# Cross-attention with residual, layer norms and a ReLU feed-forward block

A Trainium2 kernel in raw Bass, and a series of changes to it. Each change is traced through the code, then its result is given.

The kernel normalises x, projects queries, keys and values for 4 batches of 16 heads, applies softmax attention, adds the output projection to x, and runs a ReLU feed-forward block between two further layer norms. The query, key and value projections and the scores use float32r high and low halves, so that each product is a sum of two or three matmuls accumulated in one PSUM bank. Heads are handled in 8 pairs per batch inside a hardware loop over `b` on ScalarE, VectorE, TensorE and the sync queue; in the loop scores, transposed probabilities and attention sums each have their own PSUM banks, while feed-forward pieces share `v_bank` with the value projections. Semaphores with counts derived from `b`, `p` and `i` order most hand-overs between engines in the loops, and four `credits` increments open the first round of bank and buffer reuse. The first units are prepared before the loop, and the last batch's feed-forward work follows it.

## The inputs

The reference program's inputs, by name, type and shape:

~~~text
x: float32 [4, 256, 128]
ctx_768: float32 [4, 512, 96]
L0_xattn_Wq: float32 [128, 1024]
L0_xattn_Wk: float32 [96, 1024]
L0_xattn_Wv: float32 [96, 1024]
L0_xattn_Wo: float32 [1024, 128]
L0_xattn_bo: float32 [128]
L0_ffn_router_w: float32 [8, 128]
L0_ffn_router_b: float32 [8]
L0_ffn_w1: float32 [8, 128, 512]
L0_ffn_b1: float32 [8, 512]
L0_ffn_w2: float32 [8, 512, 128]
L0_ffn_b2: float32 [8, 128]
L0_ffn_gamma: float32 [128]
L0_ffn_beta: float32 [128]
~~~

## The kernel

This version passes the check below.

~~~python
from contextlib import ExitStack
import concourse.bass as bass
from concourse import mybir
ALU = mybir.AluOpType
ACT = mybir.ActivationFunctionType
F32 = mybir.dt.float32
F32R = mybir.dt.float32r
AX_X = mybir.AxisListType.X
EPS = 1e-5
def xattn_ffn_kernel(nc, x, ctxT, Wq, Wk, Wv, Wo, bo, w1, b1T, w2, b2, gamma, beta, out):
    P = 128
    N, D = x.shape
    C, NKB = ctxT.shape
    INNER = Wq.shape[1]
    DH = 64
    H = INNER // DH
    F = w1.shape[1]
    B = 4
    NQ, NK = N // B, NKB // B
    PAIRS = H // 2
    UNITS = B * PAIRS
    QT, KT, TT = NQ // P, NK // P, NQ // P
    NT = N // P
    FC = F // P
    LN_GROUPS = ((0, 2), (2, 8))
    XT_GROUPS = ((0, 2), (2, 6), (6, 8))
    HALF = INNER // 2
    SCALE = DH ** -0.5
    assert D == P and NK == 512 and QT == 2 and KT == 4 and FC == 4 and PAIRS == 8 and C <= P
    with ExitStack() as ctx:
        def sb(name, shape, dt=F32):
            return ctx.enter_context(nc.sbuf_tensor(name, shape, dt))
        def bank(name):
            return ctx.enter_context(nc.psum_tensor(name, [P, 512], F32))
        def sem(name):
            return ctx.enter_context(nc.semaphore(name))
        x_sb = sb("x_sb", [P, NT, D])
        wq_sb = sb("wq_sb", [D, INNER])
        wk_sb = sb("wk_sb", [C, INNER])
        ctx_sb = sb("ctx_sb", [C, NKB])
        wv_sb = sb("wv_sb", [C, INNER])
        wo_sb = sb("wo_sb", [P, PAIRS, D])
        w1_sb = sb("w1_sb", [D, F])
        w2_sb = sb("w2_sb", [P, FC, D])
        b1_sb = sb("b1_sb", [P, FC])
        rows = sb("rows", [P, 4, D])
        bo_b, b2_b, gamma_b, beta_b = (rows[:, k, :] for k in range(4))
        ctx_hi, ctx_lo = sb("ctx_hi", [C, NKB], F32R), sb("ctx_lo", [C, NKB], F32R)
        wv_hi, wv_lo = sb("wv_hi", [C, INNER], F32R), sb("wv_lo", [C, INNER], F32R)
        wq_hi, wq_lo = sb("wq_hi", [D, INNER], F32R), sb("wq_lo", [D, INNER], F32R)
        wk_hi, wk_lo = sb("wk_hi", [C, INNER], F32R), sb("wk_lo", [C, INNER], F32R)
        xnT_hi, xnT_lo = sb("xnT_hi", [D, N], F32R), sb("xnT_lo", [D, N], F32R)
        q_hh = sb("q_hh", [P, 2, 2, NQ], F32R)
        k_hl = sb("k_hl", [P, 2, 2, NK], F32R)
        q_lo = sb("q_lo", [P, 2, NQ], F32R)
        cv_hi = [sb(f"cv_hi{h}", [C, NK], F32R) for h in range(2)]
        cv_lo = [sb(f"cv_lo{h}", [C, NK], F32R) for h in range(2)]
        ident = sb("ident", [P, P])
        xn = sb("xn", [P, NT, D])
        values = sb("values", [P, KT, INNER])
        probs = sb("probs", [P, 4, NK])
        probsT = sb("probsT", [P, 2, 2, KT, NQ])
        negmax = sb("negmax", [P, 2, 4])
        den = sb("den", [P, 2, 4])
        rden = sb("rden", [P, 2, 4])
        attnT = sb("attnT", [P, 2, NQ])
        neghalf, eps = sb("neghalf", [P, NT]), sb("eps", [P, NT])
        st1, mv1 = sb("st1", [P, NT, 6]), sb("mv1", [P, NT, 2])
        ve1, rs1 = sb("ve1", [P, NT]), sb("rs1", [P, NT])
        st2, mv2 = sb("st2", [P, TT, 6]), sb("mv2", [P, TT, 2])
        ve2, rs2 = sb("ve2", [P, TT]), sb("rs2", [P, TT])
        st3, mv3 = sb("st3", [P, TT, 6]), sb("mv3", [P, TT, 2])
        ve3, rs3 = sb("ve3", [P, TT]), sb("rs3", [P, TT])
        carrier2, carrier3 = sb("carrier2", [P, 1]), sb("carrier3", [P, 1])
        credits = sb("credits", [P, 4])
        xbo = sb("xbo", [P, NT, D])
        x2 = sb("x2", [P, TT, D])
        x2b = sb("x2b", [P, TT, D])
        t_sb = sb("t_sb", [P, TT, D])
        tb2 = sb("tb2", [P, TT, D])
        tT = sb("tT", [D, NQ])
        hid = sb("hid", [P, FC, NQ])
        y_sb = sb("y_sb", [P, TT, D])
        yg = sb("yg", [P, TT, D])
        out_sb = sb("out_sb", [P, NT, D])
        score_bank = [bank(f"score_bank{i}") for i in range(2)]
        ptr_bank = bank("ptr_bank")
        pv_bank = bank("pv_bank")
        q_bank, k_bank = bank("q_bank"), bank("k_bank")
        v_bank = bank("v_bank")
        last_ptr = (ptr_bank, q_bank, k_bank, score_bank[0])
        tail_bank = (*score_bank, q_bank, k_bank)
        wo_bank = bank("wo_bank")
        ld_x0, ld_x1, ld_wq, ld_wk, ld_wv = sem("ld_x0"), sem("ld_x1"), sem("ld_wq"), sem("ld_wk"), sem("ld_wv")
        ld_ctx0, ld_ctx1 = sem("ld_ctx0"), sem("ld_ctx1")
        ld_wo, ld_ffn, ld_rows = sem("ld_wo"), sem("ld_ffn"), sem("ld_rows")
        ld_cv = [sem("ld_cv0"), sem("ld_cv1")]
        consts_made = sem("consts_made")
        ctx_hi_made, ctx_lo_made = sem("ctx_hi_made"), sem("ctx_lo_made")
        ctx_rest = sem("ctx_rest")
        wk_hi_made, wk_lo_made = sem("wk_hi_made"), sem("wk_lo_made")
        wq_hi_made, wq_lo_made = sem("wq_hi_made"), sem("wq_lo_made")
        wv_hi_made, wv_lo_made = sem("wv_hi_made"), sem("wv_lo_made")
        w_rest = sem("w_rest")
        ln1_stats, ln1_aggr, ln1_eps, ln1_rstd = sem("ln1_stats"), sem("ln1_aggr"), sem("ln1_eps"), sem("ln1_rstd")
        xn_made, xT_done, xT_hi_made, xT_lo_made = sem("xn_made"), sem("xT_done"), sem("xT_hi_made"), sem("xT_lo_made")
        xbo_made = sem("xbo_made")
        q_done, q_hi_made, q_lo_made = sem("q_done"), sem("q_hi_made"), sem("q_lo_made")
        q_doubled = [sem("q_doubled0"), sem("q_doubled1")]
        k_done, k_hi_made, k_lo_made = sem("k_done"), sem("k_hi_made"), sem("k_lo_made")
        v_done, v_kept = sem("v_done"), sem("v_kept")
        scored, maxed, exped = sem("scored"), sem("maxed"), sem("exped")
        rden_made, normed, transposed = sem("rden_made"), sem("normed"), sem("transposed")
        ptr_kept = sem("ptr_kept")
        pv_done, attn_kept, wo_done = sem("pv_done"), sem("attn_kept"), sem("wo_done")
        ln2_stats, ln2_aggr, ln2_eps, ln2_rstd = (sem(s) for s in ("ln2_stats", "ln2_aggr", "ln2_eps", "ln2_rstd"))
        t_made, tb2_made = sem("t_made"), sem("tb2_made")
        ffn_done = sem("ffn_done")
        ffn_kept = sem("ffn_kept")
        y_made, ln3_stats, ln3_aggr, ln3_eps, ln3_rstd = (sem(s) for s in ("y_made", "ln3_stats", "ln3_aggr", "ln3_eps", "ln3_rstd"))
        wo_kept = sem("wo_kept")
        x2b_made, yg_made = sem("x2b_made"), sem("yg_made")
        out_made, stored = sem("out_made"), sem("stored")
        tail_hid = sem("tail_hid")
        tail_relu = [sem("tail_relu_act"), sem("tail_relu_dve")]
        def cols(b, n):
            return slice(b * n, b * n + n) if isinstance(b, int) else bass.ds(b * n, n)
        def after(b):
            return nc.s_assert_within(b + 1, 1, B - 1,
                                      skip_runtime_bounds_check_because="used only where b < B - 1")
        def before(b):
            return (b * (B - 1)) // B
        def when(eng, holds, cond, emit):
            if holds:
                emit()
            else:
                with eng.If(cond()):
                    emit()
        block = ctx.enter_context(nc.Block())
        @block.sync
        def _(sp):
            xt = x.rearrange("(t p) d -> p t d", p=P)
            sp.dma_start(x_sb[:, 0:TT, :], xt[:, 0:TT, :]).then_inc(ld_x0, 16)
            sp.dma_start(wk_sb[:, :], Wk).then_inc(ld_wk, 16)
            sp.dma_start(wv_sb[:, :], Wv).then_inc(ld_wv, 16)
            sp.dma_start(x_sb[:, TT:NT, :], xt[:, TT:NT, :]).then_inc(ld_x1, 16)
            sp.dma_start(ctx_sb[:, NK:NKB], ctxT[:, NK:NKB]).then_inc(ld_ctx1, 16)
            def double_queries(u, par):
                sp.wait_ge(q_hi_made, u + 1)
                for h in range(2):
                    src, dst = slice(h * DH, h * DH + DH), slice(DH - h * DH, P - h * DH)
                    sp.dma_start(q_hh[dst, par, h, :].bitcast(F32), q_hh[src, par, h, :].bitcast(F32)).then_inc(q_doubled[par], 16)
            def move_context(half, bb):
                for dst, src in ((cv_hi[half], ctx_hi), (cv_lo[half], ctx_lo)):
                    sp.dma_start(dst[:, :].bitcast(F32), src[:, cols(bb, NK)].bitcast(F32)).then_inc(ld_cv[half], 16)
            sp.wait_ge(ctx_hi_made, 1)
            sp.wait_ge(ctx_lo_made, 1)
            move_context(1, 0)
            double_queries(1, 1)
            sp.dma_start(wo_sb[:, :, :], Wo.rearrange("(q p) d -> p q d", p=P)).then_inc(ld_wo, 16)
            for k, row in enumerate((bo, b2, gamma, beta)):
                sp.dma_start(rows[:, k, :], row.partition_broadcast(P)).then_inc(ld_rows, 16)
            sp.dma_start(w1_sb[:, :], w1).then_inc(ld_ffn, 16)
            sp.dma_start(w2_sb[:, :, :], w2.rearrange("(c p) d -> p c d", p=P)).then_inc(ld_ffn, 16)
            sp.dma_start(b1_sb[:, :], b1T).then_inc(ld_ffn, 16)
            def store(fb):
                sp.dma_start(out[cols(fb, NQ), :].rearrange("(t p) d -> p t d", p=P),
                             out_sb[:, cols(fb, TT), :]).then_inc(stored, 16)
            with sp.Fori(0, B) as b:
                for p in range(PAIRS):
                    when(sp, p < PAIRS - 2, lambda: b < B - 1,
                         lambda: double_queries(b * PAIRS + p + 2, p % 2))
                    if p == 2:
                        with sp.If(b < B - 1):
                            sp.wait_ge(ctx_rest, b * 2 + 2)
                            sp.wait_ge(v_done, b * 8 + 4)
                            move_context(0, after(b))
                    if p == 4:
                        with sp.If(b < B - 1):
                            sp.wait_ge(v_done, b * 8 + 8)
                            move_context(1, after(b))
                    if p == 1:
                        with sp.If(b > 1):
                            sp.wait_ge(out_made, before(b) * TT + 1)
                            store(before(before(b)))
            sp.wait_ge(out_made, (B - 1) * TT + 1)
            store(B - 2)
            for t in range((B - 1) * TT, NT):
                sp.wait_ge(out_made, t + 2)
                sp.dma_start(out[t * P:t * P + P, :], out_sb[:, t, :]).then_inc(stored, 16)
            sp.wait_ge(stored, 16 * (B - 1 + TT))
        @block.gpsimd
        def _(pool):
            nc.gpsimd.memset(ident[:, :], 0.0).then_inc(consts_made, 1)
            nc.gpsimd.memset(neghalf[:, :], -0.5).then_inc(consts_made, 1)
            nc.gpsimd.memset(eps[:, :], EPS).then_inc(consts_made, 1)
            pool.wait_ge(consts_made, 3)
            nc.gpsimd.affine_select(out=ident[:, :], in_=ident[:, :], compare_op=ALU.not_equal, fill=1.0,
                                    base=0, pattern=[[-1, P]], channel_multiplier=1).then_inc(consts_made, 1)
            def rstd1(g):
                tiles = slice(*LN_GROUPS[g])
                pool.wait_ge(ln1_aggr, tiles.stop)
                nc.gpsimd.tensor_tensor(ve1[:, tiles], mv1[:, tiles, 1], eps[:, tiles], ALU.add).then_inc(ln1_eps, 1)
                pool.wait_ge(ln1_eps, g + 1)
                nc.gpsimd.tensor_tensor(rs1[:, tiles], ve1[:, tiles], neghalf[:, tiles], ALU.pow).then_inc(ln1_rstd, 1)
            def split(hi, lo, full, s_made, base):
                nc.gpsimd.tensor_copy(hi, full).then_inc(s_made, 1)
                pool.wait_ge(s_made, base + 1)
                nc.gpsimd.tensor_tensor(lo, full, hi.bitcast(F32), ALU.subtract).then_inc(s_made, 1)
            rstd1(0)
            rstd1(1)
            upper = slice(HALF, INNER)
            pool.wait_ge(ld_wv, 16)
            split(wv_hi[:, upper], wv_lo[:, upper], wv_sb[:, upper], w_rest, 0)
            pool.wait_ge(ld_wk, 16)
            split(wk_hi[:, upper], wk_lo[:, upper], wk_sb[:, upper], w_rest, 2)
            pool.wait_ge(ld_wq, 16)
            split(wq_hi[:, upper], wq_lo[:, upper], wq_sb[:, upper], w_rest, 4)
            pool.wait_ge(ld_ctx1, 16)
            for b in range(1, B):
                c = cols(b, NK)
                split(ctx_hi[:, c], ctx_lo[:, c], ctx_sb[:, c], ctx_rest, 2 * b - 2)
            pool.wait_ge(ld_rows, 4 * 16)
            pool.wait_ge(ld_x0, 16)
            pool.wait_ge(ld_x1, 16)
            nc.gpsimd.tensor_tensor(xbo[:, :, :], x_sb[:, :, :],
                                    bo_b.unsqueeze(1).to_broadcast([P, NT, D]), ALU.add).then_inc(xbo_made, 1)
            def per_tile(row):
                return row.unsqueeze(1).to_broadcast([P, TT, D])
            with pool.Fori(0, B) as b:
                pool.wait_ge(ln2_aggr, b * TT + TT)
                nc.gpsimd.tensor_tensor(ve2[:, :], mv2[:, :, 1], eps[:, 0:TT], ALU.add).then_inc(ln2_eps, 1)
                pool.wait_ge(ln2_eps, b + 1)
                nc.gpsimd.tensor_tensor(rs2[:, :], ve2[:, :], neghalf[:, 0:TT], ALU.pow).then_inc(ln2_rstd, 1)
                nc.gpsimd.tensor_tensor(x2b[:, :, :], x2[:, :, :], per_tile(beta_b), ALU.add).then_inc(x2b_made, 1)
                pool.wait_ge(t_made, b * TT + TT)
                nc.gpsimd.tensor_tensor(tb2[:, :, :], t_sb[:, :, :], per_tile(b2_b), ALU.add).then_inc(tb2_made, 1)
                pool.wait_ge(ln3_aggr, b * TT + TT)
                nc.gpsimd.tensor_tensor(ve3[:, :], mv3[:, :, 1], eps[:, 0:TT], ALU.add).then_inc(ln3_eps, 1)
                pool.wait_ge(ln3_eps, b + 1)
                nc.gpsimd.tensor_tensor(rs3[:, :], ve3[:, :], neghalf[:, 0:TT], ALU.pow).then_inc(ln3_rstd, 1)
        @block.scalar
        def _(act):
            act.dma_start(ctx_sb[:, 0:NK], ctxT[:, 0:NK]).then_inc(ld_ctx0, 16)
            act.dma_start(wq_sb[:, :], Wq).then_inc(ld_wq, 16)
            def keep_xT_hi(g, src):
                lo, hi = XT_GROUPS[g]
                act.wait_ge(xT_done, g + 1)
                nc.scalar.activation(xnT_hi[:, lo * P:hi * P], src[:, 0:(hi - lo) * P], ACT.Copy).then_inc(xT_hi_made, 1)
            def keep_q_hi(u, par, src=q_bank):
                act.wait_ge(q_done, u + 1)
                for h in range(2):
                    r = slice(h * DH, h * DH + DH)
                    ins = nc.scalar.activation(q_hh[r, par, h, :], src[r, 0:NQ], ACT.Copy, scale=SCALE)
                ins.then_inc(q_hi_made, 1)
            def keep_k_hi(u, par, src=k_bank):
                act.wait_ge(k_done, u + 1)
                for h in range(2):
                    r = slice(h * DH, h * DH + DH)
                    ins = nc.scalar.activation(k_hl[r, par, h, :], src[r, :], ACT.Copy)
                ins.then_inc(k_hi_made, 1)
            def keep_values(n, half, kt, src=v_bank):
                act.wait_ge(v_done, n + 1)
                nc.scalar.activation(values[:, kt, half * HALF:half * HALF + HALF], src[:, :],
                                     ACT.Copy).then_inc(v_kept, 1)
            def exp_tile(n, par, i):
                act.wait_ge(maxed, n + 1)
                nc.scalar.activation(probs[:, i, :], score_bank[i % 2][:, :], ACT.Exp, bias=negmax[:, par, i:i + 1],
                                     accum_out=den[:, par, i:i + 1]).then_inc(exped, 1)
            def keep_transposed(n, par, i, src=ptr_bank):
                h, qt = i // QT, i % QT
                act.wait_ge(transposed, n + 1)
                nc.scalar.activation(probsT[:, par, h, :, qt * P:qt * P + P],
                                     src[:, :].rearrange("k (t q) -> k t q", t=KT),
                                     ACT.Copy).then_inc(ptr_kept, 1)
            def keep_tT(fb):
                act.wait_ge(ffn_done, fb * 4 + 1)
                nc.scalar.activation(tT[:, :], v_bank[:, 0:NQ], ACT.Copy).then_inc(ffn_kept, 1)
            def keep_hidden(fb, k):
                act.wait_ge(ld_ffn, 3 * 16)
                act.wait_ge(ffn_done, fb * 4 + 2 + k)
                for j in range(2):
                    c = 2 * k + j
                    ins = nc.scalar.activation(hid[:, c, :], v_bank[:, j * NQ:j * NQ + NQ], ACT.Relu,
                                               bias=b1_sb[:, c:c + 1])
                ins.then_inc(ffn_kept, 1)
            def high_half(hi, full, s_loaded, s_made):
                act.wait_ge(s_loaded, 16)
                nc.scalar.activation(hi, full, ACT.Copy).then_inc(s_made, 1)
            high_half(ctx_hi[:, 0:NK], ctx_sb[:, 0:NK], ld_ctx0, ctx_hi_made)
            high_half(wk_hi[:, 0:HALF], wk_sb[:, 0:HALF], ld_wk, wk_hi_made)
            high_half(wq_hi[:, 0:HALF], wq_sb[:, 0:HALF], ld_wq, wq_hi_made)
            high_half(wv_hi[:, 0:HALF], wv_sb[:, 0:HALF], ld_wv, wv_hi_made)
            keep_k_hi(0, 0)
            keep_xT_hi(0, ptr_bank)
            keep_q_hi(0, 0)
            act.wait_ge(q_hi_made, 1)
            for h in range(2):
                r, across = slice(h * DH, h * DH + DH), slice(DH - h * DH, P - h * DH)
                ins = nc.scalar.activation(q_hh[across, 0, h, :], q_hh[r, 0, h, :].bitcast(F32), ACT.Copy)
            ins.then_inc(q_doubled[0], 32)
            keep_k_hi(1, 1, score_bank[1])
            keep_q_hi(1, 1, wo_bank)
            exp_tile(0, 0, 0)
            keep_values(0, 0, 0)
            exp_tile(1, 0, 1)
            keep_values(1, 0, 1, pv_bank)
            exp_tile(2, 0, 2)
            keep_values(2, 0, 2, ptr_bank)
            exp_tile(3, 0, 3)
            keep_values(3, 0, 3)
            keep_xT_hi(1, pv_bank)
            keep_xT_hi(2, wo_bank)
            with act.Fori(0, B) as b:
                def slot(p):
                    par, nxt = p % 2, (p + 1) % 2
                    n = b * (4 * PAIRS) + 4 * p
                    for i in range(4):
                        keep_transposed(n + i, par, i)
                        when(act, p < PAIRS - 1, lambda: b < B - 1, lambda: exp_tile(n + 4 + i, nxt, i))
                        if i == 0:
                            when(act, p < PAIRS - 2, lambda: b < B - 1,
                                 lambda: keep_q_hi(b * PAIRS + p + 2, par))
                        if i == 1:
                            when(act, p < PAIRS - 2, lambda: b < B - 1,
                                 lambda: keep_k_hi(b * PAIRS + p + 2, par))
                            if p == 3:
                                when(act, False, lambda: b > 0, lambda: keep_tT(before(b)))
                            if p in (4, 5):
                                when(act, False, lambda: b > 0, lambda: keep_hidden(before(b), p - 4))
                    when(act, p < 4, lambda: b < B - 1,
                         lambda: keep_values(b * 8 + 4 + p, 1 if p < 4 else 0, p % 4))
                for p in range(PAIRS):
                    when(act, p < PAIRS - 1, lambda: b < B - 1, lambda: slot(p))
            for i in range(4):
                keep_transposed(UNITS * 4 - 4 + i, 1, i, last_ptr[i])
            keep_tT(B - 1)
            for c in range(0, FC, 2):
                act.wait_ge(tail_hid, c + 1)
                nc.scalar.activation(hid[:, c, :], tail_bank[c][:, 0:NQ], ACT.Relu,
                                     bias=b1_sb[:, c:c + 1]).then_inc(tail_relu[0], 1)
        @block.vector
        def _(dve):
            def stats(st, mv, src, tiles, s_stats, s_aggr, base, carrier=None):
                for k, t in enumerate(tiles):
                    nc.vector.bn_stats(st[:, t, :], src[:, t, :]).then_inc(s_stats, 1)
                for k, t in enumerate(tiles):
                    if isinstance(base, int):
                        dve.wait_ge(s_stats, base + k + 1)
                    elif k == 0:
                        dve.wait_ge(s_stats, base + len(tiles))
                        nc.vector.memset(carrier[:, :], 0.0)
                    nc.vector.bn_aggr(mv[:, t, :], st[:, t, :]).then_inc(s_aggr, 1)
            def apply_norm(dst, src, mv, rs, t, s_made):
                nc.vector.tensor_scalar(dst[:, t, :], src[:, t, :], mv[:, t, 0:1], rs[:, t:t + 1],
                                        ALU.subtract, ALU.mult).then_inc(s_made, 1)
            def low_half(lo, full, hi, s_made):
                nc.vector.tensor_tensor(lo, full, hi.bitcast(F32), ALU.subtract).then_inc(s_made, 1)
            def keep_xT_lo(g, src):
                lo, hi = XT_GROUPS[g]
                dve.wait_ge(xT_hi_made, g + 1)
                low_half(xnT_lo[:, lo * P:hi * P], src[:, 0:(hi - lo) * P], xnT_hi[:, lo * P:hi * P], xT_lo_made)
            def keep_q_lo(u, par, src=q_bank):
                dve.wait_ge(q_hi_made, u + 1)
                for h in range(2):
                    r = slice(h * DH, h * DH + DH)
                    ins = nc.vector.scalar_tensor_tensor(out=q_lo[r, par, :], in0=src[r, 0:NQ], scalar=SCALE,
                                                         in1=q_hh[r, par, h, :].bitcast(F32),
                                                         op0=ALU.mult, op1=ALU.subtract)
                ins.then_inc(q_lo_made, 1)
            def keep_k_lo(u, par, src=k_bank):
                dve.wait_ge(k_hi_made, u + 1)
                for h in range(2):
                    r, across = slice(h * DH, h * DH + DH), slice(DH - h * DH, P - h * DH)
                    ins = nc.vector.tensor_tensor(k_hl[across, par, h, :], src[r, :],
                                                  k_hl[r, par, h, :].bitcast(F32), ALU.subtract)
                ins.then_inc(k_lo_made, 1)
            def row_max(n, par, i):
                dve.wait_ge(scored, n + 1)
                nc.vector.tensor_reduce(negmax[:, par, i:i + 1], score_bank[i % 2][:, :], AX_X, ALU.max,
                                        negate=True).then_inc(maxed, 1)
            def row_rden(n, par, i):
                dve.wait_ge(exped, n + 1)
                nc.vector.reciprocal(rden[:, par, i:i + 1], den[:, par, i:i + 1]).then_inc(rden_made, 1)
            def row_norm(n, par, i):
                dve.wait_ge(rden_made, n + 1)
                nc.vector.tensor_scalar(probs[:, i, :], probs[:, i, :], rden[:, par, i:i + 1], None,
                                        ALU.mult).then_inc(normed, 1)
            def keep_attn(u, par):
                dve.wait_ge(pv_done, u + 1)
                nc.vector.tensor_copy(attnT[:, par, :], pv_bank[:, 0:NQ]).then_inc(attn_kept, 1)
            def residual(fb):
                dve.wait_ge(wo_done, fb * PAIRS + PAIRS)
                dve.wait_ge(xbo_made, 1)
                dve.wait_ge(out_made, fb * TT + 1)
                xr = xbo[:, 2 * fb:2 * fb + TT, :] if isinstance(fb, int) else xbo[:, bass.ds(fb * TT, TT), :]
                nc.vector.tensor_tensor(x2[:, :, :], wo_bank[:, 0:NQ].rearrange("p (t d) -> p t d", t=TT), xr,
                                        ALU.add).then_inc(wo_kept, 1)
                dve.wait_ge(wo_kept, fb + 2)
                stats(st2, mv2, x2, range(TT), ln2_stats, ln2_aggr, fb * TT, carrier2)
            def norm2(fb):
                dve.wait_ge(ln2_rstd, fb + 1)
                for t in range(TT):
                    apply_norm(t_sb, x2, mv2, rs2, t, t_made)
            def finish_y(fb, done):
                dve.wait_ge(ffn_done, done)
                dve.wait_ge(tb2_made, fb + 1)
                nc.vector.tensor_tensor(y_sb[:, :, :], v_bank[:, 0:NQ].rearrange("p (t d) -> p t d", t=TT),
                                        tb2[:, :, :], ALU.add).then_inc(ffn_kept, 1)
            def y_stats(fb, kept):
                dve.wait_ge(ffn_kept, kept)
                stats(st3, mv3, y_sb, range(TT), ln3_stats, ln3_aggr, fb * TT, carrier3)
            def last_sum(fb):
                dve.wait_ge(ln3_rstd, fb + 1)
                for t in range(TT):
                    nc.vector.scalar_tensor_tensor(out=yg[:, t, :], in0=y_sb[:, t, :], scalar=mv3[:, t, 0:1],
                                                   in1=gamma_b, op0=ALU.subtract, op1=ALU.mult).then_inc(yg_made, 1)
                dve.wait_ge(x2b_made, fb + 1)
                for t in range(TT):
                    dve.wait_ge(yg_made, fb * TT + t + 1)
                    o = out_sb[:, fb * TT + t, :] if isinstance(fb, int) else \
                        out_sb[:, bass.ds(fb * TT + t, 1), :].rearrange("p t d -> p (t d)")
                    nc.vector.scalar_tensor_tensor(out=o, in0=yg[:, t, :], scalar=rs3[:, t:t + 1],
                                                   in1=x2b[:, t, :], op0=ALU.mult, op1=ALU.add).then_inc(out_made, 1)
            nc.vector.memset(credits[:, 0:1], 0.0).then_inc(ffn_kept, 4)
            nc.vector.memset(credits[:, 1:2], 0.0).then_inc(wo_kept, 1)
            nc.vector.memset(credits[:, 2:3], 0.0).then_inc(out_made, 1)
            nc.vector.memset(credits[:, 3:4], 0.0).then_inc(ptr_kept, 1)
            def stats1(g):
                stats(st1, mv1, x_sb, range(*LN_GROUPS[g]), ln1_stats, ln1_aggr, LN_GROUPS[g][0])
            def norm1(g):
                dve.wait_ge(ln1_rstd, g + 1)
                for t in range(*LN_GROUPS[g]):
                    apply_norm(xn, x_sb, mv1, rs1, t, xn_made)
            dve.wait_ge(ld_x0, 16)
            stats1(0)
            dve.wait_ge(ctx_hi_made, 1)
            low_half(ctx_lo[:, 0:NK], ctx_sb[:, 0:NK], ctx_hi[:, 0:NK], ctx_lo_made)
            dve.wait_ge(wk_hi_made, 1)
            low_half(wk_lo[:, 0:HALF], wk_sb[:, 0:HALF], wk_hi[:, 0:HALF], wk_lo_made)
            norm1(0)
            dve.wait_ge(wq_hi_made, 1)
            low_half(wq_lo[:, 0:HALF], wq_sb[:, 0:HALF], wq_hi[:, 0:HALF], wq_lo_made)
            dve.wait_ge(ld_x1, 16)
            stats1(1)
            keep_xT_lo(0, ptr_bank)
            keep_k_lo(0, 0)
            dve.wait_ge(wv_hi_made, 1)
            low_half(wv_lo[:, 0:HALF], wv_sb[:, 0:HALF], wv_hi[:, 0:HALF], wv_lo_made)
            keep_q_lo(0, 0)
            keep_k_lo(1, 1, score_bank[1])
            keep_q_lo(1, 1, wo_bank)
            row_max(0, 0, 0)
            row_rden(0, 0, 0)
            row_max(1, 0, 1)
            row_norm(0, 0, 0)
            row_rden(1, 0, 1)
            row_max(2, 0, 2)
            row_norm(1, 0, 1)
            norm1(1)
            row_rden(2, 0, 2)
            row_max(3, 0, 3)
            row_norm(2, 0, 2)
            keep_xT_lo(1, pv_bank)
            keep_xT_lo(2, wo_bank)
            with dve.Fori(0, B) as b:
                def slot(p):
                    par, nxt = p % 2, (p + 1) % 2
                    n = b * (4 * PAIRS) + 4 * p
                    for i in range(4):
                        if i == 0:
                            row_rden(n + 3, par, 3)
                        if i == 3:
                            when(dve, p > 0, lambda: b > 0, lambda: keep_attn(b * PAIRS + p - 1, nxt))
                        def sums_and_max():
                            if i:
                                row_rden(n + 4 + i - 1, nxt, i - 1)
                            row_max(n + 4 + i, nxt, i)
                        when(dve, p < PAIRS - 1, lambda: b < B - 1, sums_and_max)
                        if i == 1:
                            when(dve, p < PAIRS - 2, lambda: b < B - 1,
                                 lambda: keep_q_lo(b * PAIRS + p + 2, par))
                        if i == 2:
                            when(dve, p < PAIRS - 2, lambda: b < B - 1,
                                 lambda: keep_k_lo(b * PAIRS + p + 2, par))
                        if i == 0:
                            row_norm(n + 3, par, 3)
                        else:
                            when(dve, p < PAIRS - 1, lambda: b < B - 1,
                                 lambda: row_norm(n + 4 + i - 1, nxt, i - 1))
                        if i == 2 and p == 1:
                            when(dve, False, lambda: b > 0, lambda: residual(before(b)))
                        if i == 0 and p == 2:
                            when(dve, False, lambda: b > 0, lambda: norm2(before(b)))
                        if i == 2 and p == 6:
                            when(dve, False, lambda: b > 0, lambda: finish_y(before(b), before(b) * 4 + 4))
                        if i == 3 and p == 6:
                            when(dve, False, lambda: b > 0, lambda: y_stats(before(b), before(b) * 4 + 8))
                        if i == 1 and p == 7:
                            when(dve, False, lambda: b > 0, lambda: last_sum(before(b)))
                for p in range(PAIRS):
                    when(dve, p < PAIRS - 1, lambda: b < B - 1, lambda: slot(p))
            row_rden(UNITS * 4 - 1, 1, 3)
            row_norm(UNITS * 4 - 1, 1, 3)
            keep_attn(UNITS - 2, 0)
            last_sum(B - 2)
            keep_attn(UNITS - 1, 1)
            residual(B - 1)
            norm2(B - 1)
            for c in range(1, FC, 2):
                dve.wait_ge(tail_hid, c + 1)
                nc.vector.tensor_scalar(hid[:, c, :], tail_bank[c][:, 0:NQ], b1_sb[:, c:c + 1], 0.0,
                                        ALU.add, ALU.max).then_inc(tail_relu[1], 1)
            finish_y(B - 1, (B - 1) * 4 + 2)
            y_stats(B - 1, B * 4 + 2)
            last_sum(B - 1)
        @block.tensor
        def _(pe):
            def three(dst, w, m, start=True):
                (w_hi, w_lo), (m_hi, m_lo) = w, m
                nc.tensor.matmul(dst, w_hi, m_hi, start=start, stop=False)
                nc.tensor.matmul(dst, w_hi, m_lo, start=False, stop=False)
                return nc.tensor.matmul(dst, w_lo, m_hi, start=False, stop=True)
            def transpose_x(g, dst):
                lo, hi = XT_GROUPS[g]
                pe.wait_ge(xn_made, hi)
                for t in range(lo, hi):
                    ins = nc.tensor.transpose(dst[:, (t - lo) * P:(t - lo) * P + P], xn[:, t, :], ident[:, :])
                ins.then_inc(xT_done, 1)
            def project_q(p, bb, dst=q_bank):
                c = slice(p * P, p * P + P)
                three(dst[:, 0:NQ], (wq_hi[:, c], wq_lo[:, c]),
                      (xnT_hi[:, cols(bb, NQ)], xnT_lo[:, cols(bb, NQ)])).then_inc(q_done, 1)
            def project_k(p, bb, dst=k_bank):
                c = slice(p * P, p * P + P)
                three(dst[:, :], (wk_hi[:, c], wk_lo[:, c]),
                      (ctx_hi[:, cols(bb, NK)], ctx_lo[:, cols(bb, NK)])).then_inc(k_done, 1)
            def value_piece(chi, clo, half, kt, dst=v_bank):
                k, c = slice(kt * P, kt * P + P), slice(half * HALF, half * HALF + HALF)
                three(dst[:, :], (chi[:, k], clo[:, k]), (wv_hi[:, c], wv_lo[:, c])).then_inc(v_done, 1)
            def score(par, i):
                h, qt = i // QT, i % QT
                q, r = slice(qt * P, qt * P + P), slice(h * DH, h * DH + DH)
                nc.tensor.matmul(score_bank[i % 2][:, :], q_hh[:, par, h, q], k_hl[:, par, h, :], start=True, stop=False)
                nc.tensor.matmul(score_bank[i % 2][:, :], q_lo[r, par, q], k_hl[r, par, h, :],
                                 start=False, stop=True).then_inc(scored, 1)
            def transpose_probs(i, dst=ptr_bank):
                for kt in range(KT):
                    ins = nc.tensor.transpose(dst[:, kt * P:kt * P + P], probs[:, i, kt * P:kt * P + P],
                                              ident[:, :])
                ins.then_inc(transposed, 1)
            def times_values(p, par, key_tiles):
                for kt in key_tiles:
                    for h in range(2):
                        c = (2 * p + h) * DH
                        ins = nc.tensor.matmul(pv_bank[h * DH:h * DH + DH, 0:NQ], values[:, kt, c:c + DH],
                                               probsT[:, par, h, kt, :], start=(kt == 0), stop=(kt == KT - 1))
                if kt == KT - 1:
                    ins.then_inc(pv_done, 1)
            def out_project(p, par):
                for t in range(TT):
                    ins = nc.tensor.matmul(wo_bank[:, t * D:t * D + D], attnT[:, par, t * P:t * P + P],
                                           wo_sb[:, p, :], start=(p == 0 and t == 0), stop=(p == PAIRS - 1),
                                           skip_group_check=True)
                ins.then_inc(wo_done, 1)
            def ffn_piece(k, fb):
                if k == 0:
                    pe.wait_ge(t_made, fb * TT + TT)
                    for t in range(TT):
                        ins = nc.tensor.transpose(v_bank[:, t * P:t * P + P], t_sb[:, t, :], ident[:, :])
                elif k < 3:
                    pe.wait_ge(ffn_kept, fb * 4 + 4 + k)
                    for j in range(2):
                        c = 2 * (k - 1) + j
                        ins = nc.tensor.matmul(v_bank[:, j * NQ:j * NQ + NQ], w1_sb[:, c * P:c * P + P], tT[:, :],
                                               start=True, stop=True)
                else:
                    pe.wait_ge(ffn_kept, fb * 4 + 4 + 3)
                    for t in range(TT):
                        for c in range(FC):
                            ins = nc.tensor.matmul(v_bank[:, t * D:t * D + D], hid[:, c, t * P:t * P + P],
                                                   w2_sb[:, c, :], start=(c == 0), stop=(c == FC - 1))
                ins.then_inc(ffn_done, 1)
            pe.wait_ge(ctx_lo_made, 1)
            pe.wait_ge(wk_lo_made, 1)
            project_k(0, 0)
            pe.wait_ge(consts_made, 4)
            transpose_x(0, ptr_bank)
            project_k(1, 0, score_bank[1])
            pe.wait_ge(wq_lo_made, 1)
            pe.wait_ge(xT_lo_made, 1)
            project_q(0, 0)
            project_q(1, 0, wo_bank)
            pe.wait_ge(wv_lo_made, 1)
            value_piece(ctx_hi, ctx_lo, 0, 0)
            pe.wait_ge(q_lo_made, 1)
            pe.wait_ge(k_lo_made, 1)
            pe.wait_ge(q_doubled[0], 32)
            score(0, 0)
            value_piece(ctx_hi, ctx_lo, 0, 1, pv_bank)
            pe.wait_ge(k_lo_made, 2)
            score(0, 1)
            value_piece(ctx_hi, ctx_lo, 0, 2, ptr_bank)
            pe.wait_ge(exped, 1)
            score(0, 2)
            pe.wait_ge(exped, 2)
            score(0, 3)
            pe.wait_ge(v_kept, 2)
            value_piece(ctx_hi, ctx_lo, 0, 3)
            transpose_x(1, pv_bank)
            pe.wait_ge(q_lo_made, 2)
            transpose_x(2, wo_bank)
            pe.wait_ge(v_kept, 3)
            with pe.Fori(0, B) as b:
                def slot(p):
                    par, nxt = p % 2, (p + 1) % 2
                    u = b * PAIRS + p
                    n = b * (4 * PAIRS) + 4 * p
                    for i in range(4):
                        def next_score():
                            pe.wait_ge(exped, n + i + 3)
                            if i == 0:
                                pe.wait_ge(q_lo_made, u + 2)
                                pe.wait_ge(k_lo_made, u + 2)
                                pe.wait_ge(q_doubled[nxt], b * (32 * PAIRS // 2) + 32 * ((p + 1) // 2 + 1))
                            score(nxt, i)
                        when(pe, p < PAIRS - 1, lambda: b < B - 1, next_score)
                        pe.wait_ge(normed, n + i + 1)
                        pe.wait_ge(ptr_kept, n + i + 1)
                        transpose_probs(i)
                        if i == 0:
                            def next_queries():
                                if p == 2:
                                    pe.wait_ge(w_rest, 6)
                                project_q((p + 2) % PAIRS, b if p < PAIRS - 2 else after(b))
                            when(pe, p < PAIRS - 2, lambda: b < B - 1, next_queries)
                            def out_project_before():
                                pe.wait_ge(attn_kept, before(b) * PAIRS + PAIRS - 1 if p == 0 else u - 1)
                                if p == 2:
                                    pe.wait_ge(wo_kept, b + 1)
                                out_project((p - 2) % PAIRS, par)
                            when(pe, p > 1, lambda: b > 0, out_project_before)
                            def prev_values():
                                if p == 1:
                                    pe.wait_ge(xT_lo_made, len(XT_GROUPS))
                                    pe.wait_ge(ld_wo, 16)
                                    pe.wait_ge(ld_ffn, 3 * 16)
                                if p in (1, 5):
                                    pe.wait_ge(v_kept, b * 8 + 4 + p - 1)
                                times_values((p - 1) % PAIRS, nxt, range(0, KT // 2))
                            when(pe, p > 0, lambda: b > 0, prev_values)
                        if i == 1:
                            def next_keys():
                                if p == 6:
                                    pe.wait_ge(ctx_rest, b * 2 + 2)
                                project_k((p + 2) % PAIRS, b if p < PAIRS - 2 else after(b))
                            when(pe, p < PAIRS - 2, lambda: b < B - 1, next_keys)
                            def next_ffn_piece():
                                when(pe, p < 5, lambda: b < B - 1, lambda: pe.wait_ge(v_kept, b * 8 + 4 + p))
                                ffn_piece(p - 3, before(b))
                            if 3 <= p <= 6:
                                when(pe, False, lambda: b > 0, next_ffn_piece)
                        if i == 2:
                            when(pe, p > 0, lambda: b > 0,
                                 lambda: times_values((p - 1) % PAIRS, nxt, range(KT // 2, KT)))
                        if i == 3:
                            def next_value_piece():
                                pe.wait_ge(v_kept, b * 8 + 4 + p)
                                if 3 <= p <= 6:
                                    pe.wait_ge(ffn_kept, b * 4 + p - 2)
                                if p == 0:
                                    pe.wait_ge(w_rest, 2)
                                half = 1 if p < 4 else 0
                                pe.wait_ge(ld_cv[half], (b + 1) * 32)
                                value_piece(cv_hi[half], cv_lo[half], half, p % 4)
                            when(pe, p < 4, lambda: b < B - 1, next_value_piece)
                for p in range(PAIRS):
                    when(pe, p < PAIRS - 1, lambda: b < B - 1, lambda: slot(p))
            pe.wait_ge(ptr_kept, UNITS * 4 - 3)
            for i in range(4):
                if i == 3:
                    pe.wait_ge(attn_kept, UNITS - 2)
                    out_project(PAIRS - 3, 1)
                    times_values(PAIRS - 2, 0, range(KT))
                pe.wait_ge(normed, UNITS * 4 - 3 + i)
                transpose_probs(i, last_ptr[i])
            pe.wait_ge(attn_kept, UNITS - 1)
            out_project(PAIRS - 2, 0)
            pe.wait_ge(ptr_kept, UNITS * 4 + 1)
            times_values(PAIRS - 1, 1, range(KT))
            pe.wait_ge(attn_kept, UNITS)
            out_project(PAIRS - 1, 1)
            ffn_piece(0, B - 1)
            pe.wait_ge(ffn_kept, B * 4 + 1)
            for c in range(FC):
                nc.tensor.matmul(tail_bank[c][:, 0:NQ], w1_sb[:, c * P:c * P + P], tT[:, :],
                                 start=True, stop=True).then_inc(tail_hid, 1)
            for c in range(FC):
                pe.wait_ge(tail_relu[c % 2], c // 2 + 1)
                for t in range(TT):
                    ins = nc.tensor.matmul(v_bank[:, t * D:t * D + D], hid[:, c, t * P:t * P + P], w2_sb[:, c, :],
                                           start=(c == 0 and t == 0), stop=(c == FC - 1), skip_group_check=True)
            ins.then_inc(ffn_done, 1)
def kernel(x, ctx_768, L0_xattn_Wq, L0_xattn_Wk, L0_xattn_Wv, L0_xattn_Wo, L0_xattn_bo,
           L0_ffn_router_w, L0_ffn_router_b, L0_ffn_w1, L0_ffn_b1, L0_ffn_w2, L0_ffn_b2,
           L0_ffn_gamma, L0_ffn_beta):
    import numpy as np
    import concourse.bacc as bacc
    from concourse.bass_utils import run_bass_kernel_spmd
    B, NQ, D = x.shape
    C = ctx_768.shape[2]
    P = 128
    arrays = {
        "x": np.asarray(x).reshape(B * NQ, D),
        "ctxT": np.asarray(ctx_768).transpose(2, 0, 1).reshape(C, -1),
        "Wq": np.asarray(L0_xattn_Wq),
        "Wk": np.asarray(L0_xattn_Wk),
        "Wv": np.asarray(L0_xattn_Wv),
        "Wo": np.asarray(L0_xattn_Wo),
        "bo": np.asarray(L0_xattn_bo),
        "w1": np.asarray(L0_ffn_w1)[0],
        "b1T": np.asarray(L0_ffn_b1)[0].reshape(-1, P).T,
        "w2": np.asarray(L0_ffn_w2)[0],
        "b2": np.asarray(L0_ffn_b2)[0],
        "gamma": np.asarray(L0_ffn_gamma),
        "beta": np.asarray(L0_ffn_beta),
    }
    arrays = {f"in_{k}": np.ascontiguousarray(v) for k, v in arrays.items()}
    nc = bacc.Bacc("TRN2", target_bir_lowering=False, num_devices=1)
    args = [nc.dram_tensor(k, v.shape, mybir.dt.from_np(v.dtype), kind="ExternalInput").ap()
            for k, v in arrays.items()]
    args.append(nc.dram_tensor("out", (B * NQ, D), F32, kind="ExternalOutput").ap())
    xattn_ffn_kernel(nc, *args)
    r = run_bass_kernel_spmd(nc, [arrays], core_ids=[0])
    return r.results[0]["out"].reshape(B, NQ, D)
~~~

## The check

Each version is built for the chip and then run in the instruction-level simulator with its race detector on. The run must end, and the outputs must be finite and agree with the reference within bounds. A version can fail by a data race (a PSUM bank conflict among them), a semaphore race, a deadlock, NaN or inf, wrong values, a read of memory that it has not written, or a refusal by the build. The simulator fills memory that was never written with NaN and refuses most reads of bytes that still belong to an earlier tile.

## Change 1, to the kernel above

~~~diff
--- before.py
+++ after.py
@@ -88,7 +88,6 @@
         pv_bank = bank("pv_bank")
         q_bank, k_bank = bank("q_bank"), bank("k_bank")
         v_bank = bank("v_bank")
-        last_ptr = (ptr_bank, q_bank, k_bank, score_bank[0])
         tail_bank = (*score_bank, q_bank, k_bank)
         wo_bank = bank("wo_bank")
         ld_x0, ld_x1, ld_wq, ld_wk, ld_wv = sem("ld_x0"), sem("ld_x1"), sem("ld_wq"), sem("ld_wk"), sem("ld_wv")
@@ -267,11 +266,11 @@
                 act.wait_ge(maxed, n + 1)
                 nc.scalar.activation(probs[:, i, :], score_bank[i % 2][:, :], ACT.Exp, bias=negmax[:, par, i:i + 1],
                                      accum_out=den[:, par, i:i + 1]).then_inc(exped, 1)
-            def keep_transposed(n, par, i, src=ptr_bank):
+            def keep_transposed(n, par, i):
                 h, qt = i // QT, i % QT
                 act.wait_ge(transposed, n + 1)
                 nc.scalar.activation(probsT[:, par, h, :, qt * P:qt * P + P],
-                                     src[:, :].rearrange("k (t q) -> k t q", t=KT),
+                                     ptr_bank[:, :].rearrange("k (t q) -> k t q", t=KT),
                                      ACT.Copy).then_inc(ptr_kept, 1)
             def keep_tT(fb):
                 act.wait_ge(ffn_done, fb * 4 + 1)
@@ -294,10 +293,9 @@
             keep_k_hi(0, 0)
             keep_xT_hi(0, ptr_bank)
             keep_q_hi(0, 0)
-            act.wait_ge(q_hi_made, 1)
             for h in range(2):
                 r, across = slice(h * DH, h * DH + DH), slice(DH - h * DH, P - h * DH)
-                ins = nc.scalar.activation(q_hh[across, 0, h, :], q_hh[r, 0, h, :].bitcast(F32), ACT.Copy)
+                ins = nc.scalar.activation(q_hh[across, 0, h, :], q_bank[r, 0:NQ], ACT.Copy, scale=SCALE)
             ins.then_inc(q_doubled[0], 32)
             keep_k_hi(1, 1, score_bank[1])
             keep_q_hi(1, 1, wo_bank)
@@ -312,7 +310,7 @@
             keep_xT_hi(1, pv_bank)
             keep_xT_hi(2, wo_bank)
             with act.Fori(0, B) as b:
-                def slot(p):
+                for p in range(PAIRS):
                     par, nxt = p % 2, (p + 1) % 2
                     n = b * (4 * PAIRS) + 4 * p
                     for i in range(4):
@@ -330,10 +328,6 @@
                                 when(act, False, lambda: b > 0, lambda: keep_hidden(before(b), p - 4))
                     when(act, p < 4, lambda: b < B - 1,
                          lambda: keep_values(b * 8 + 4 + p, 1 if p < 4 else 0, p % 4))
-                for p in range(PAIRS):
-                    when(act, p < PAIRS - 1, lambda: b < B - 1, lambda: slot(p))
-            for i in range(4):
-                keep_transposed(UNITS * 4 - 4 + i, 1, i, last_ptr[i])
             keep_tT(B - 1)
             for c in range(0, FC, 2):
                 act.wait_ge(tail_hid, c + 1)
@@ -441,8 +435,6 @@
             norm1(0)
             dve.wait_ge(wq_hi_made, 1)
             low_half(wq_lo[:, 0:HALF], wq_sb[:, 0:HALF], wq_hi[:, 0:HALF], wq_lo_made)
-            dve.wait_ge(ld_x1, 16)
-            stats1(1)
             keep_xT_lo(0, ptr_bank)
             keep_k_lo(0, 0)
             dve.wait_ge(wv_hi_made, 1)
@@ -451,6 +443,8 @@
             keep_k_lo(1, 1, score_bank[1])
             keep_q_lo(1, 1, wo_bank)
             row_max(0, 0, 0)
+            dve.wait_ge(ld_x1, 16)
+            stats1(1)
             row_rden(0, 0, 0)
             row_max(1, 0, 1)
             row_norm(0, 0, 0)
@@ -464,7 +458,7 @@
             keep_xT_lo(1, pv_bank)
             keep_xT_lo(2, wo_bank)
             with dve.Fori(0, B) as b:
-                def slot(p):
+                for p in range(PAIRS):
                     par, nxt = p % 2, (p + 1) % 2
                     n = b * (4 * PAIRS) + 4 * p
                     for i in range(4):
@@ -498,12 +492,6 @@
                             when(dve, False, lambda: b > 0, lambda: y_stats(before(b), before(b) * 4 + 8))
                         if i == 1 and p == 7:
                             when(dve, False, lambda: b > 0, lambda: last_sum(before(b)))
-                for p in range(PAIRS):
-                    when(dve, p < PAIRS - 1, lambda: b < B - 1, lambda: slot(p))
-            row_rden(UNITS * 4 - 1, 1, 3)
-            row_norm(UNITS * 4 - 1, 1, 3)
-            keep_attn(UNITS - 2, 0)
-            last_sum(B - 2)
             keep_attn(UNITS - 1, 1)
             residual(B - 1)
             norm2(B - 1)
@@ -544,9 +532,9 @@
                 nc.tensor.matmul(score_bank[i % 2][:, :], q_hh[:, par, h, q], k_hl[:, par, h, :], start=True, stop=False)
                 nc.tensor.matmul(score_bank[i % 2][:, :], q_lo[r, par, q], k_hl[r, par, h, :],
                                  start=False, stop=True).then_inc(scored, 1)
-            def transpose_probs(i, dst=ptr_bank):
+            def transpose_probs(i):
                 for kt in range(KT):
-                    ins = nc.tensor.transpose(dst[:, kt * P:kt * P + P], probs[:, i, kt * P:kt * P + P],
+                    ins = nc.tensor.transpose(ptr_bank[:, kt * P:kt * P + P], probs[:, i, kt * P:kt * P + P],
                                               ident[:, :])
                 ins.then_inc(transposed, 1)
             def times_values(p, par, key_tiles):
@@ -612,7 +600,7 @@
             transpose_x(2, wo_bank)
             pe.wait_ge(v_kept, 3)
             with pe.Fori(0, B) as b:
-                def slot(p):
+                for p in range(PAIRS):
                     par, nxt = p % 2, (p + 1) % 2
                     u = b * PAIRS + p
                     n = b * (4 * PAIRS) + 4 * p
@@ -674,19 +662,9 @@
                                 pe.wait_ge(ld_cv[half], (b + 1) * 32)
                                 value_piece(cv_hi[half], cv_lo[half], half, p % 4)
                             when(pe, p < 4, lambda: b < B - 1, next_value_piece)
-                for p in range(PAIRS):
-                    when(pe, p < PAIRS - 1, lambda: b < B - 1, lambda: slot(p))
-            pe.wait_ge(ptr_kept, UNITS * 4 - 3)
-            for i in range(4):
-                if i == 3:
-                    pe.wait_ge(attn_kept, UNITS - 2)
-                    out_project(PAIRS - 3, 1)
-                    times_values(PAIRS - 2, 0, range(KT))
-                pe.wait_ge(normed, UNITS * 4 - 3 + i)
-                transpose_probs(i, last_ptr[i])
+            pe.wait_ge(ptr_kept, UNITS * 4 + 1)
             pe.wait_ge(attn_kept, UNITS - 1)
             out_project(PAIRS - 2, 0)
-            pe.wait_ge(ptr_kept, UNITS * 4 + 1)
             times_values(PAIRS - 1, 1, range(KT))
             pe.wait_ge(attn_kept, UNITS)
             out_project(PAIRS - 1, 1)
~~~

The change runs pair 7 of the last `b` inside the loops on ScalarE, VectorE and TensorE in place of the separate `last_ptr` tail, moves `stats1(1)` after `row_max(0, 0, 0)`, and doubles the first queries from `q_bank`. Two things are to be checked: whether `q_bank` still holds unit 0 when ScalarE reads it again, and whether every wait in the last `slot` is met.

`project_q(0, 0)` fills `q_bank`, and TensorE's next write there is `project_q` for pair 2 inside the loop, behind `pe.wait_ge(q_doubled[0], 32)`. The second ScalarE read therefore still finds unit 0. In the last pair `n` is 124: `normed` reaches 3 + 124 + 1 = 128, `ptr_kept` reaches 1 + 128 = 129 = `UNITS * 4 + 1`, and `attn_kept` reaches 31 and then 32, so those waits are met.

What decides is the other reader of `q_bank`. The last activation of `keep_q_hi(0, 0)` raises `q_hi_made` to 1, and `keep_q_lo(0, 0)` on VectorE waits for that alone before reading `src[r, 0:NQ]` from `q_bank`. The doubling activations come after that increment on ScalarE and signal only `q_doubled[0]`, which TensorE awaits. Every ScalarE count VectorE has awaited by then was raised before the doubling.

Both engines can thus read `q_bank` rows 0 to 63 together. The Trainium skill's PSUM page says two engines on one bank and quadrant collide, reads included.

Verdict: it fails with a data race.

Result: the version failed with a data race.

~~~text
PsumBankConflict: PSUM bank conflict (core 0): DVE READ(q_bank) and the earlier Activation READ(q_bank) both use PSUM bank 4, partitions 0-31, and nothing orders them: the earlier instruction is Activation instruction #12 and engine DVE is only synchronized with Activation instructions through #11. Two engines may not access one 2048-byte PSUM bank within the same 32-partition quadrant at the same time, reads included and whether or not their bytes overlap (here partitions 0-63 on Activation and 0-63 on DVE): the bank is one single-ported RAM per partition and the hardware does not arbitrate. On trn2 the NEFF runs to completion and NRT reports TRAINIUM_NC_ERROR_TYPE_PSUM_COLLISION (NRT_EXEC_COMPLETED_WITH_ERR, code 1004), a colliding read can return corrupted data and a colliding Activation or DVE write is mostly dropped; measured for every pairing of a PE write, an Activation read or write and a DVE read or write in one block, clean across quadrants and across banks. Order the two with a semaphore wait, or put them on different banks. (neuron-cc's scheduler fences such pairs, in a pass concourse does not run; Tile serializes the accesses to each PSUM bank.)
[cut]
~~~

## Change 2, to the kernel above

~~~diff
--- before.py
+++ after.py
@@ -488,6 +488,15 @@
                         else:
                             when(dve, p < PAIRS - 1, lambda: b < B - 1,
                                  lambda: row_norm(n + 4 + i - 1, nxt, i - 1))
+                        if i == 3 and p == 0:
+                            def other_stats():
+                                dve.wait_ge(ld_x1, 16)
+                                stats1(1)
+                            when(dve, False, lambda: b < 1, other_stats)
+                        if i == 0 and p == 2:
+                            when(dve, False, lambda: b < 1, lambda: norm1(1))
+                        if i == 2 and p in (2, 3):
+                            when(dve, False, lambda: b < 1, lambda: keep_xT_lo(p - 1, v_bank))
                         if i == 2 and p == 1:
                             when(dve, False, lambda: b > 0, lambda: residual(before(b)))
                         if i == 0 and p == 2:
~~~

The change adds to the VectorE loop, under `b < 1`, calls of `stats1(1)`, `norm1(1)` and `keep_xT_lo(p - 1, v_bank)`, and leaves the calls before the loop in place. Two things are to be checked: whether `v_bank` holds the transposed `xn` tiles when `keep_xT_lo` reads it, and whether the waits on `ln1_stats` and `ln1_rstd` order the accesses of the added calls.

TensorE puts the transposed `xn` tiles elsewhere: `transpose_x(1, pv_bank)` and `transpose_x(2, wo_bank)`. In `b` = 0, `v_bank` receives value pieces from `value_piece`. At `p` = 2, `keep_xT_lo(p - 1, v_bank)` would subtract `xnT_hi` from projected values and spoil `xnT_lo`. That is a real fault, but VectorE meets `other_stats` first, at `p` = 0.

Before the loop `stats1(0)` and `stats1(1)` raise `ln1_stats` to 2 + 6 = 8. The added `stats1(1)` rewrites `st1` for tiles 2 to 7, taking the count to 9 through 14, while its `dve.wait_ge(s_stats, base + k + 1)` still asks for 3 to 8. All six waits are already met, so `bn_aggr` of tile 2 reads `st1` unordered against the `bn_stats` just issued. `norm1(1)` likewise waits for an `ln1_rstd` of 2, already reached.

The Trainium skill's VectorE page says same-engine order does not make a read after a write safe. It measured one intervening operation as enough, and five stand here, so this race breaks the check's rule alone; the `v_bank` fault would harm a chip.

Verdict: it fails with a data race.

Result: the version failed with a data race.

~~~text
RaceCondition: Single-core race (core 0)
READ(st1) without proper synchronization with prior op WRITE(st1) which is DVE instruction #70, but this READ is only synchronized with DVE instructions through #67.
Prior Instruction I-888 : DVE BNStats wait:S[ld_x1]>=16 out=[dt.float32@st1_set+12:[[48, 128], [1, 6]]] in=[dt.float32@x_sb_set+256:[[1024, 128], [1, 128]]]  update:S[ln1_stats]++1
Current Instruction I-895 : DVE BNStatsAggregate wait:S[ln1_stats]>=3 out=[dt.float32@mv1_set+4:[[16, 128], [1, 2]]] in=[dt.float32@st1_set+12:[[48, 128], [1, 6]]]  update:S[ln1_aggr]++1
~~~

## Change 3, to the kernel above

~~~diff
--- before.py
+++ after.py
@@ -88,7 +88,6 @@
         pv_bank = bank("pv_bank")
         q_bank, k_bank = bank("q_bank"), bank("k_bank")
         v_bank = bank("v_bank")
-        last_ptr = (ptr_bank, q_bank, k_bank, score_bank[0])
         tail_bank = (*score_bank, q_bank, k_bank)
         wo_bank = bank("wo_bank")
         ld_x0, ld_x1, ld_wq, ld_wk, ld_wv = sem("ld_x0"), sem("ld_x1"), sem("ld_wq"), sem("ld_wk"), sem("ld_wv")
@@ -267,11 +266,11 @@
                 act.wait_ge(maxed, n + 1)
                 nc.scalar.activation(probs[:, i, :], score_bank[i % 2][:, :], ACT.Exp, bias=negmax[:, par, i:i + 1],
                                      accum_out=den[:, par, i:i + 1]).then_inc(exped, 1)
-            def keep_transposed(n, par, i, src=ptr_bank):
+            def keep_transposed(n, par, i):
                 h, qt = i // QT, i % QT
                 act.wait_ge(transposed, n + 1)
                 nc.scalar.activation(probsT[:, par, h, :, qt * P:qt * P + P],
-                                     src[:, :].rearrange("k (t q) -> k t q", t=KT),
+                                     ptr_bank[:, :].rearrange("k (t q) -> k t q", t=KT),
                                      ACT.Copy).then_inc(ptr_kept, 1)
             def keep_tT(fb):
                 act.wait_ge(ffn_done, fb * 4 + 1)
@@ -312,7 +311,7 @@
             keep_xT_hi(1, pv_bank)
             keep_xT_hi(2, wo_bank)
             with act.Fori(0, B) as b:
-                def slot(p):
+                for p in range(PAIRS):
                     par, nxt = p % 2, (p + 1) % 2
                     n = b * (4 * PAIRS) + 4 * p
                     for i in range(4):
@@ -330,10 +329,6 @@
                                 when(act, False, lambda: b > 0, lambda: keep_hidden(before(b), p - 4))
                     when(act, p < 4, lambda: b < B - 1,
                          lambda: keep_values(b * 8 + 4 + p, 1 if p < 4 else 0, p % 4))
-                for p in range(PAIRS):
-                    when(act, p < PAIRS - 1, lambda: b < B - 1, lambda: slot(p))
-            for i in range(4):
-                keep_transposed(UNITS * 4 - 4 + i, 1, i, last_ptr[i])
             keep_tT(B - 1)
             for c in range(0, FC, 2):
                 act.wait_ge(tail_hid, c + 1)
@@ -441,8 +436,6 @@
             norm1(0)
             dve.wait_ge(wq_hi_made, 1)
             low_half(wq_lo[:, 0:HALF], wq_sb[:, 0:HALF], wq_hi[:, 0:HALF], wq_lo_made)
-            dve.wait_ge(ld_x1, 16)
-            stats1(1)
             keep_xT_lo(0, ptr_bank)
             keep_k_lo(0, 0)
             dve.wait_ge(wv_hi_made, 1)
@@ -451,6 +444,8 @@
             keep_k_lo(1, 1, score_bank[1])
             keep_q_lo(1, 1, wo_bank)
             row_max(0, 0, 0)
+            dve.wait_ge(ld_x1, 16)
+            stats1(1)
             row_rden(0, 0, 0)
             row_max(1, 0, 1)
             row_norm(0, 0, 0)
@@ -464,7 +459,7 @@
             keep_xT_lo(1, pv_bank)
             keep_xT_lo(2, wo_bank)
             with dve.Fori(0, B) as b:
-                def slot(p):
+                for p in range(PAIRS):
                     par, nxt = p % 2, (p + 1) % 2
                     n = b * (4 * PAIRS) + 4 * p
                     for i in range(4):
@@ -498,12 +493,6 @@
                             when(dve, False, lambda: b > 0, lambda: y_stats(before(b), before(b) * 4 + 8))
                         if i == 1 and p == 7:
                             when(dve, False, lambda: b > 0, lambda: last_sum(before(b)))
-                for p in range(PAIRS):
-                    when(dve, p < PAIRS - 1, lambda: b < B - 1, lambda: slot(p))
-            row_rden(UNITS * 4 - 1, 1, 3)
-            row_norm(UNITS * 4 - 1, 1, 3)
-            keep_attn(UNITS - 2, 0)
-            last_sum(B - 2)
             keep_attn(UNITS - 1, 1)
             residual(B - 1)
             norm2(B - 1)
@@ -612,7 +601,7 @@
             transpose_x(2, wo_bank)
             pe.wait_ge(v_kept, 3)
             with pe.Fori(0, B) as b:
-                def slot(p):
+                for p in range(PAIRS):
                     par, nxt = p % 2, (p + 1) % 2
                     u = b * PAIRS + p
                     n = b * (4 * PAIRS) + 4 * p
@@ -674,19 +663,9 @@
                                 pe.wait_ge(ld_cv[half], (b + 1) * 32)
                                 value_piece(cv_hi[half], cv_lo[half], half, p % 4)
                             when(pe, p < 4, lambda: b < B - 1, next_value_piece)
-                for p in range(PAIRS):
-                    when(pe, p < PAIRS - 1, lambda: b < B - 1, lambda: slot(p))
-            pe.wait_ge(ptr_kept, UNITS * 4 - 3)
-            for i in range(4):
-                if i == 3:
-                    pe.wait_ge(attn_kept, UNITS - 2)
-                    out_project(PAIRS - 3, 1)
-                    times_values(PAIRS - 2, 0, range(KT))
-                pe.wait_ge(normed, UNITS * 4 - 3 + i)
-                transpose_probs(i, last_ptr[i])
+            pe.wait_ge(ptr_kept, UNITS * 4 + 1)
             pe.wait_ge(attn_kept, UNITS - 1)
             out_project(PAIRS - 2, 0)
-            pe.wait_ge(ptr_kept, UNITS * 4 + 1)
             times_values(PAIRS - 1, 1, range(KT))
             pe.wait_ge(attn_kept, UNITS)
             out_project(PAIRS - 1, 1)
~~~

The change runs pair 7 of the last `b` inside the loops on ScalarE, VectorE and TensorE, drops the `last_ptr` tail, and moves `stats1(1)` after `row_max(0, 0, 0)`. Two things are to be checked: whether `ptr_kept`, `normed` and `attn_kept` reach the counts awaited in that pair and after it, and whether `ln1_aggr` reaches `rstd1(1)` in time for `norm1(1)` without a cyclic wait.

In pair 7 of `b` = 3, `n` is 124 and `u` is 31. `row_norm` runs 3 times before the loop, 4 times in each of 31 pairs and once in the last, 128 in all; TensorE waits for 125 to 128, and the 128th stands at `i` = 0, ahead of `last_sum`. `ptr_kept` holds a credit of 1, so waits for 125 to 128 need 124 to 127 copies, and `UNITS * 4 + 1` = 129 needs all 128. `attn_kept` is 30 from units 0 to 29; `times_values` at `i` = 2 gives `pv_done` 31, which lets `keep_attn` make 31, and `keep_attn(UNITS - 1, 1)` makes 32. Each of these counts is reached, and the same waits keep every transpose into `ptr_bank` behind the copy before it and the last `times_values` behind the `pv_bank` read of unit 30.

`rstd1(1)` needs `ln1_aggr` 8: 2 from `stats1(0)` and 6 from the moved `stats1(1)`, whose `ln1_stats` waits of 3 to 8 match its own six increments. It follows `row_max(0, 0, 0)`, which needs `scored` 1; that score uses `xn` tiles 0 and 1 and so only `rstd1(0)`. `norm1(1)` stands later on VectorE than `stats1(1)`, so the chain runs forward without a circle.

Verdict: it passes the check.

Result: the version passed the check.
